# Expert FFN phase: first expert's weight load and hi/lo split moved into the routing block, with list, transpose, output and weighting steps reordered on PE, ACT and DVE

A Trainium2 kernel in raw Bass, reviewed for correctness before it was run.

## The reference

~~~python
import numpy as np
import jax
import jax.numpy as jnp
def _softmax(x, axis=-1):
    return jax.nn.softmax(x, axis=axis)
def _gelu(x):
    return jax.nn.gelu(x, approximate=True)
def _silu(x):
    return jax.nn.silu(x)
def _sigmoid(x):
    return jax.nn.sigmoid(x)
def _layernorm(x, axis=-1, eps=1e-05):
    m = jnp.mean(x, axis=axis, keepdims=True)
    v = jnp.var(x, axis=axis, keepdims=True)
    return (x - m) / jnp.sqrt(v + eps)
def _scatter_add(tgt, idx, src, axis=0):
    return tgt.at[idx].add(src)
def _segment_sum(src, seg, n):
    return jax.ops.segment_sum(src, seg, n)
kernel_name = 'mk_xattn_ffn_d1_seqx_r2_af06b2'
def setup_inputs(seed: int=0):
    np.random.seed(seed)
    _w = jnp.asarray
    def _rec_inputs():
        import jax
        import jax.numpy as jnp
        _rk = jax.random.key(seed)
        x = 7.22e-05 + 1 * jax.random.normal(jax.random.fold_in(_rk, 1), (16, 512, 512), jnp.float32)
        _lenS = 512 - jax.random.randint(jax.random.fold_in(_rk, 7), (16,), 0, max(1, 512 // 4) + 1, jnp.int32)
        _lenS2 = 512 - jax.random.randint(jax.random.fold_in(_rk, 8), (16,), 0, max(1, 512 // 4) + 1, jnp.int32)
        _ctx_1024P = jax.random.normal(jax.random.fold_in(_rk, 11), (16, 16, 512), jnp.float32)
        _ctx_1024c = jax.random.dirichlet(jax.random.fold_in(_rk, 511), 0.3 * jnp.ones((16,), jnp.float32), (16, 512))
        _ctx_1024t = jnp.einsum('bsk,bkd->bsd', _ctx_1024c, _ctx_1024P)
        _ctx_1024t = _ctx_1024t * jax.lax.rsqrt(jnp.mean(jnp.square(_ctx_1024t)) + 1e-12) * 0.953939
        ctx_1024 = 4.13588e-05 + 0.999923 * (_ctx_1024t + 0.3 * jax.random.normal(jax.random.fold_in(_rk, 611), (16, 512, 512), jnp.float32))
        _validS = jnp.arange(512)[None, :] < _lenS[:, None]
        _validS2 = jnp.arange(512)[None, :] < _lenS2[:, None]
        _causal = jnp.tril(jnp.ones((512, 512), dtype=bool))
        mask_Bx1x1xS2_if1 = jnp.where(jnp.ones((16, 1, 1, 512), dtype=bool), 1, 0).astype(jnp.int32)
        return (x, ctx_1024, mask_Bx1x1xS2_if1)
    x, ctx_1024, mask_Bx1x1xS2_if1 = _rec_inputs()
    def _L0_xattn_setup():
        import jax, jax.numpy as jnp
        import numpy as np
        import math
        D_MODEL = 512
        H = 16
        D_K = D_MODEL // H
        def _split_heads(x, B):
            return x.reshape(B, -1, H, D_K).transpose(0, 2, 1, 3)
        key = jax.random.key(seed)
        ks = jax.random.split(key, 12)
        B, S = (4, 1024)
        scale = 1.0 / math.sqrt(D_MODEL)
        inp = {'q': jax.random.normal(ks[0], (B, S, D_MODEL), jnp.float32), 'k': jax.random.normal(ks[1], (B, S, D_MODEL), jnp.float32), 'v': jax.random.normal(ks[2], (B, S, D_MODEL), jnp.float32), 'mask': jnp.ones((B, 1, 1, S), jnp.int32), 'wq': jax.random.normal(ks[3], (D_MODEL, D_MODEL), jnp.float32) * scale, 'bq': jax.random.normal(ks[4], (D_MODEL,), jnp.float32) * scale, 'wk': jax.random.normal(ks[5], (D_MODEL, D_MODEL), jnp.float32) * scale, 'bk': jax.random.normal(ks[6], (D_MODEL,), jnp.float32) * scale, 'wv': jax.random.normal(ks[7], (D_MODEL, D_MODEL), jnp.float32) * scale, 'bv': jax.random.normal(ks[8], (D_MODEL,), jnp.float32) * scale, 'wo': jax.random.normal(ks[9], (D_MODEL, D_MODEL), jnp.float32) * scale, 'bo': jax.random.normal(ks[10], (D_MODEL,), jnp.float32) * scale}
        return inp
    _L0_xattn_all = _L0_xattn_setup()
    _L0_xattn_in = {k: v for k, v in _L0_xattn_all.items() if k in ('wq', 'bq', 'wk', 'bk', 'wv', 'bv', 'wo', 'bo')}
    del _L0_xattn_all
    def _L0_ffn_setup():
        import jax, jax.numpy as jnp
        import numpy as np
        B, T, C, H, E = (4, 1024, 512, 1024, 8)
        CAPACITY_FACTOR = 1.0
        key = jax.random.key(seed)
        ks = jax.random.split(key, 5)
        scale = 0.02
        return {'x': jax.random.normal(ks[0], (B, T, C), dtype=jnp.float32), 'Wg': jax.random.normal(ks[1], (E, C), dtype=jnp.float32) * scale, 'W1': jax.random.normal(ks[2], (E, H, C), dtype=jnp.float32) * scale, 'W2': jax.random.normal(ks[3], (E, C, H), dtype=jnp.float32) * scale, 'W3': jax.random.normal(ks[4], (E, H, C), dtype=jnp.float32) * scale}
    _L0_ffn_all = _L0_ffn_setup()
    _L0_ffn_in = {k: v for k, v in _L0_ffn_all.items() if k in ('Wg', 'W1', 'W2', 'W3')}
    del _L0_ffn_all
    return {'x': x, 'ctx_1024': ctx_1024, 'mask_Bx1x1xS2_if1': mask_Bx1x1xS2_if1, 'L0_xattn_wq': _L0_xattn_in['wq'], 'L0_xattn_bq': _L0_xattn_in['bq'], 'L0_xattn_wk': _L0_xattn_in['wk'], 'L0_xattn_bk': _L0_xattn_in['bk'], 'L0_xattn_wv': _L0_xattn_in['wv'], 'L0_xattn_bv': _L0_xattn_in['bv'], 'L0_xattn_wo': _L0_xattn_in['wo'], 'L0_xattn_bo': _L0_xattn_in['bo'], 'L0_ffn_Wg': _L0_ffn_in['Wg'], 'L0_ffn_W1': _L0_ffn_in['W1'], 'L0_ffn_W2': _L0_ffn_in['W2'], 'L0_ffn_W3': _L0_ffn_in['W3']}
def reference(x, ctx_1024, mask_Bx1x1xS2_if1, L0_xattn_wq, L0_xattn_bq, L0_xattn_wk, L0_xattn_bk, L0_xattn_wv, L0_xattn_bv, L0_xattn_wo, L0_xattn_bo, L0_ffn_Wg, L0_ffn_W1, L0_ffn_W2, L0_ffn_W3):
    import jax
    import jax.numpy as jnp
    def _L0_xattn_ref(q, k, v, mask, wq, bq, wk, bk, wv, bv, wo, bo):
        import jax, jax.numpy as jnp
        import numpy as np
        import math
        D_MODEL = 512
        H = 16
        D_K = D_MODEL // H
        def _split_heads(x, B):
            return x.reshape(B, -1, H, D_K).transpose(0, 2, 1, 3)
        B = q.shape[0]
        qh = _split_heads(q @ wq.T + bq, B)
        kh = _split_heads(k @ wk.T + bk, B)
        vh = _split_heads(v @ wv.T + bv, B)
        scores = jnp.einsum('bhqd,bhkd->bhqk', qh, kh) / math.sqrt(D_K)
        scores = jnp.where(mask == 0, jnp.float32(-1000000000.0), scores)
        attn = jax.nn.softmax(scores, axis=-1)
        out = jnp.einsum('bhqk,bhkd->bhqd', attn, vh)
        out = out.transpose(0, 2, 1, 3).reshape(B, -1, D_MODEL)
        return out @ wo.T + bo
    def _L0_ffn_ref(x, Wg, W1, W2, W3):
        import jax, jax.numpy as jnp
        import numpy as np
        B, T, C, H, E = (4, 1024, 512, 1024, 8)
        CAPACITY_FACTOR = 1.0
        b, t, c = x.shape
        e = Wg.shape[0]
        n = b * t
        capacity = max(1, int(CAPACITY_FACTOR * n / e))
        x_flat = x.reshape(n, c)
        scores = (x_flat @ Wg.T).T
        top_vals, token_idx = jax.lax.top_k(scores, capacity)
        token_w = jax.nn.softmax(top_vals, axis=-1)
        xg = x_flat[token_idx]
        h = jax.nn.silu(jnp.einsum('eic,ehc->eih', xg, W1)) * jnp.einsum('eic,ehc->eih', xg, W3)
        y = jnp.einsum('eih,ech->eic', h, W2) * token_w[..., None]
        out = jnp.zeros_like(x_flat).at[token_idx.reshape(-1)].add(y.reshape(-1, c))
        return out.reshape(b, t, c)
    x = x + _L0_xattn_ref(_layernorm(x, axis=-1), ctx_1024, ctx_1024, mask_Bx1x1xS2_if1, L0_xattn_wq, L0_xattn_bq, L0_xattn_wk, L0_xattn_bk, L0_xattn_wv, L0_xattn_bv, L0_xattn_wo, L0_xattn_bo)
    x = x + _L0_ffn_ref(_layernorm(x, axis=-1), L0_ffn_Wg, L0_ffn_W1, L0_ffn_W2, L0_ffn_W3)
    return x
_drawn_inputs = setup_inputs
def setup_inputs(seed=0):
    import zlib
    import numpy as np
    out = dict(_drawn_inputs(seed))
    spreads = {}
    factors = {'L0_xattn_bq': 6.792,
     'L0_xattn_bk': 8.0,
     'L0_ffn_Wg': 8.0,
     'L0_ffn_W1': 8.0,
     'L0_ffn_W2': 8.0,
     'L0_ffn_W3': 8.0}
    for name, (base, spread) in spreads.items():
        noise = np.random.default_rng([zlib.crc32(name.encode()), seed]).standard_normal(out[name].shape)
        drawn = base * np.exp(spread * noise) if base else spread * noise
        out[name] = jnp.asarray(drawn.astype(out[name].dtype))
    for name, factor in factors.items():
        out[name] = (out[name] * factor).astype(out[name].dtype)
    return out
~~~

## The kernel before

This version passed the check below.

Parts that the change does not touch are left out, as marked.

~~~python
from contextlib import ExitStack
import numpy as np
import concourse.bass as bass
from concourse import mybir
F32 = mybir.dt.float32
F32R = mybir.dt.float32r
BF16 = mybir.dt.bfloat16
I32 = mybir.dt.int32
U32 = mybir.dt.uint32
ALU = mybir.AluOpType
ACT = mybir.ActivationFunctionType
AX_X = mybir.AxisListType.X
P = 128
EPS = 1e-5
MASKED = -1e9
POOL_INIT = 5
def high_part(value):
    bits = np.float32(value).view(np.uint32) & np.uint32(0xFFFFF000)
    return float(bits.view(np.float32))
def over_batches(eng, batches, body):
    body(0, True, False)
    with eng.Fori(1, batches - 1) as b:
        body(b, False, False)
    body(batches - 1, False, True)
def attention(nc, x, ctxT, mask, wT, bq, bk, bv, bo, wgT, out, xn_dram, router_dram, q_parts, k_parts):
    B, S, D = x.shape
    H, DK = 16, 32
    CT = D // P
    KT = S // P
    HG = P // DK
    NG = H // HG
    QW = S // 2
    QT = QW // P
    UNITS = NG * 2
    E = wgT.shape[2]
    SCALE = float(DK) ** -0.5
    MASK_HI = high_part(MASKED / SCALE)
    MASK_LO = float(np.float32(MASKED / SCALE)) - MASK_HI
    ROWS_MASK = 3 * DK
    ROWS_MAX = ROWS_MASK + 2
    ROWS = ROWS_MAX + 2
    MX_ROWS = 16 * 2
    with ExitStack() as ctx:
        def sb(name, shape, dt=F32):
            return ctx.enter_context(nc.sbuf_tensor(name, shape, dt))
        def psum(name, shape):
            return ctx.enter_context(nc.psum_tensor(name, shape, F32))
        def sem(name):
            return ctx.enter_context(nc.semaphore(name))
# ... lines 50 to 141 left out
        JOBS = [
# ... lines 143 to 151 left out
        WEIGHT_ORDER = "kqvo"
        OF_BATCH_BEFORE = ("o", "rt", "rs")
        OF_BATCH_AFTER = [("lt", t) for t in range(KT)] + [(kind, t) for t in range(3) for kind in "kq"] + [("v", 0)]
        PROLOGUE = OF_BATCH_AFTER
        EPILOGUE = [("o", t) for t in range(KT)] + [(k, t) for t in range(KT) for k in ("rt", "rs")]
        PER_BATCH = sum(len(place) for slot in JOBS for place in slot)
        JOBS_END = PER_BATCH * B - len(EPILOGUE)
# ... lines 159 to 204 left out
        def _(sp):
# ... lines 206 to 209 left out
            def load_x(b):
                sp.dma_start(tok[:, :, :], x[bass.ds(b, 1)].rearrange("o (t p) d -> p (o t) d", p=P)).then_inc(x_in, 16)
            def load_keep(b):
                sp.dma_start(keep[:, :].bitcast(I32), mask[bass.ds(b, 1), :].broadcast_to([P, S])).then_inc(keep_in, 16)
            def load_ctx(b, t):
                sp.dma_start(ctx_f[:, t % 2, :], rows(ctxT, b, t)).then_inc(ctx_in[t % 2], 16)
            def load_residual(b):
                sp.dma_start(tok2[:, :, :], x[bass.ds(b, 1)].rearrange("o (t p) d -> p (o t) d", p=P)).then_inc(xres_in, 16)
            def spill_q(g, t):
                sp.wait_ge(q_hi_done, g + 1)
# ... lines 220 to 246 left out
            def store_xn(b):
                sp.wait_ge(xn2, KT * (b + 1))
                sp.dma_start(xn_dram[bass.ds(b, 1)].rearrange("o (t p) d -> p (o t) d", p=P), tok2[:, :, :]).then_inc(xn2_out, 16)
            def store_router(b, t):
                sp.wait_ge(rscore_done, KT * b + t + 1)
                sp.dma_start(router_dram[bass.ds(b, 1), :, t * P:(t + 1) * P].rearrange("o e p -> e (o p)"), rscore[:, :]).then_inc(rscore_out, 16)
            load_x(0)
            load_ctx(0, 0)
# ... lines 255 to 260 left out
            for n, name in enumerate(WEIGHT_ORDER):
                if n >= 2:
                    sp.wait_ge(w_lo_done, n - 1)
                sp.dma_start(w_f[:, n % 2], wT[name].rearrange("(c p) d -> p c d", p=P)).then_inc(w_in[n % 2], 16)
                if n < 2:
                    sp.wait_ge(ctx_lo_done, n + 1)
# ... lines 267 to 339 left out
        def _(pe):
# ... lines 341 to 434 left out
            pe.wait_ge(pool_init, POOL_INIT)
            pe.wait_ge(w_lo_done, 4)
            for n, (kind, t) in enumerate(PROLOGUE):
                job(-1, kind, t, ps_job[n % 2], read_out(-1, *PROLOGUE[n - 2]) if n >= 2 else None)
# ... lines 439 to 502 left out
        def _(act):
            def read(b, kind, t, bank, done):
# ... lines 505 to 509 left out
                elif kind == "k":
                    act.wait_ge(k_f_done, g + 1)
                    nc.scalar.activation(k_st[:, 0, :], k_st[:, 1, :].bitcast(F32), ACT.Copy).then_inc(k_hi_done, 1)
                elif kind == "v":
                    act.wait_ge(job_done, done)
                    need(act, av_done, KT * (UNITS * (b + (1 if t == 0 else 0)) - 1) + t + 1)
                    nc.scalar.activation(v[:, t, :], bank[:, :], ACT.Copy).then_inc(v_done, 1)
                elif kind == "lt":
                    act.wait_ge(job_done, done)
                    nc.scalar.activation(xT_hi[:, :, t * P:(t + 1) * P], bank[:, :].rearrange("p (c q) -> p c q", c=CT), ACT.Copy).then_inc(xT_hi_done, 1)
                elif kind == "rt":
                    act.wait_ge(job_done, done)
                    if t == 0 and not (isinstance(b, int) and b >= B - 1):
                        act.wait_ge(ctx_lo_done, CT * (b + 2))
                    nc.scalar.activation(xnT, bank[:, :], ACT.Copy).then_inc(xnT_done, 1)
            def split_ctx(b, t, uses):
                act.wait_ge(ctx_in[t % 2], 16 * (2 * b + t // 2 + 1))
                if uses is not None:
                    act.wait_ge(job_done, uses)
                nc.scalar.activation(ctx_hi[:, t, :], ctx_f[:, t % 2, :], ACT.Copy).then_inc(ctx_hi_done, 1)
            def split_w(n, name):
                act.wait_ge(w_in[n % 2], 16 * (n // 2 + 1))
                nc.scalar.activation(w_hi[name][:, :, :], w_f[:, n % 2], ACT.Copy).then_inc(w_hi_done, 1)
            def exponentials(unit, kt):
                act.wait_ge(sc_exp, KT * unit + kt + 1)
# ... lines 535 to 581 left out
        def _(dve):
            def read(b, kind, t, bank, done):
                if kind == "q":
# ... lines 585 to 587 left out
                    nc.vector.scalar_tensor_tensor(out=q_st[:, 1, :], in0=bank[:, :], scalar=b_q[:, t:t + 1], in1=q_st[:, 0, :].bitcast(F32),
                                                   op0=ALU.add, op1=ALU.subtract).then_inc(q_lo_done, 1)
                elif kind == "k":
                    g = group(b, t)
# ... lines 592 to 611 left out
                elif kind == "lt":
                    dve.wait_ge(xT_hi_done, KT * (b + 1) + t + 1)
                    s = slice(t * P, (t + 1) * P)
                    nc.vector.tensor_tensor(out=xT_lo[:, :, s], in0=bank[:, :].rearrange("p (c q) -> p c q", c=CT),
                                            in1=xT_hi[:, :, s].bitcast(F32), op=ALU.subtract).then_inc(xT_lo_done, 1)
            def keep_from_mask(b):
                dve.wait_ge(keep_in, 16 * (b + 1))
# ... lines 619 to 628 left out
            def split_maxima(unit):
# ... lines 630 to 633 left out
                nc.vector.tensor_tensor(out=mx_lo, in0=ps_max[0:HG, 0, 0:QW], in1=mx_hi.bitcast(F32),
                                        op=ALU.subtract).then_inc(mx_split, 1)
            def normalise(unit, av_bank):
                dve.wait_ge(sum_done, unit + 1)
# ... lines 638 to 641 left out
            def output_lo(unit, u):
                g, q = u // 2, slice((u % 2) * QW, (u % 2 + 1) * QW)
                dve.wait_ge(at_hi_done, unit + 1)
                nc.vector.scalar_tensor_tensor(out=at_lo[:, g, q], in0=at_f[:, :], scalar=b_v[:, g:g + 1], in1=at_hi[:, g, q].bitcast(F32),
                                               op0=ALU.add, op1=ALU.subtract).then_inc(at_lo_done, 1)
            def statistics(b, tiles=range(KT)):
                dve.wait_ge(x_in, 16 * (b + 1))
# ... lines 649 to 654 left out
            def apply_norm(tokens, which, done, tiles=range(KT)):
                for t in tiles:
                    nc.vector.tensor_scalar(out=tokens[:, t, :], in0=tokens[:, t, :], scalar1=mv[:, which, t, 0:1], scalar2=rstd[:, which, t:t + 1],
                                            op0=ALU.subtract, op1=ALU.mult).then_inc(done, 1)
            dve.wait_ge(consts_in, 5 * 16)
            dve.wait_ge(pool_init, POOL_INIT)
# ... lines 661 to 666 left out
            for n, name in enumerate(WEIGHT_ORDER):
                dve.wait_ge(w_hi_done, n + 1)
                nc.vector.tensor_tensor(out=w_lo[name][:, :, :], in0=w_f[:, n % 2], in1=w_hi[name][:, :, :].bitcast(F32),
                                        op=ALU.subtract).then_inc(w_lo_done, 1)
                if n == 1:
                    dve.wait_ge(rstd1, 2)
# ... lines 673 to 737 left out
        @block.gpsimd
        def _(pool):
            def inverse_sigma(which, stats_done, count, done, made):
                pool.wait_ge(stats_done, count)
                nc.gpsimd.tensor_tensor(out=rstd[:, which, :], in0=mv[:, which, :, 1], in1=eps[:, :], op=ALU.add).then_inc(done, 1)
                pool.wait_ge(done, made + 1)
                nc.gpsimd.tensor_tensor(out=rstd[:, which, :], in0=rstd[:, which, :], in1=half[:, :], op=ALU.pow).then_inc(done, 1)
            def ctx_rest(b, t):
                pool.wait_ge(ctx_hi_done, CT * b + t + 1)
                nc.gpsimd.tensor_tensor(out=ctx_lo[:, t, :], in0=ctx_f[:, t % 2, :], in1=ctx_hi[:, t, :].bitcast(F32),
                                        op=ALU.subtract).then_inc(ctx_lo_done, 1)
            def k_rest(g):
                pool.wait_ge(k_hi_done, g + 1)
                nc.gpsimd.tensor_tensor(out=k_st[:, 1, :], in0=k_st[:, 1, :].bitcast(F32), in1=k_st[:, 0, :].bitcast(F32), op=ALU.subtract).then_inc(k_lo_done, 1)
            def residual_bias(b, t):
                pool.wait_ge(xres_in, 16 * (b + 1))
                nc.gpsimd.tensor_tensor(out=tok2[:, t, :], in0=tok2[:, t, :], in1=bo_row[:, :], op=ALU.add).then_inc(xres_b, 1)
            def add_up(unit, step):
                pool.wait_ge(exp_done, KT * unit + step + 2)
                if step == 0:
                    need(pool, sum_done, unit)
                else:
                    pool.wait_ge(psumk_done, 3 * unit + step)
                nc.gpsimd.tensor_tensor(out=psumk[:, :, :], in0=probs[:, 0] if step == 0 else psumk[:, :, :], in1=probs[:, step + 1],
                                        op=ALU.add).then_inc(psumk_done, 1)
            nc.gpsimd.memset(ident[:, :], 0.0).then_inc(pool_zero, 1)
            nc.gpsimd.memset(masked[:, :], MASK_HI).then_inc(pool_zero, 1)
            nc.gpsimd.memset(half[:, :], -0.5).then_inc(pool_init, 1)
            nc.gpsimd.memset(eps[:, :], EPS).then_inc(pool_init, 1)
            nc.gpsimd.memset(ones[:, :], 1.0).then_inc(pool_init, 1)
            pool.wait_ge(pool_zero, 2)
            nc.gpsimd.affine_select(out=ident[:, :], in_=ident[:, :], compare_op=ALU.not_equal, fill=1.0, base=0,
                                    pattern=[[-1, P]], channel_multiplier=1).then_inc(pool_init, 1)
# ... lines 771 to 773 left out
            for t in range(CT):
                ctx_rest(0, t)
            pool.wait_ge(consts_in, 5 * 16)
            for g in range(3):
                k_rest(g)
# ... lines 779 to 822 left out
def experts(nc, xn_dram, router_dram, weights, consts, out):
    T, D = xn_dram.shape
    ROWS, S = router_dram.shape
    E, CHUNKS, _, _ = weights.shape
    CAP = T // E
    TILES = T // P
    TB = S // P
    B = ROWS // E
    CT = D // P
    H = 1024
    HALF = CAP // 2
    HT = H // P
    CAPT = CAP // P
    HTT = CAPT // 2
    PARTS = 5
    GROUP = TILES // 4
    BITS = 31
    with ExitStack() as ctx:
        def sb(name, shape, dt=F32):
            return ctx.enter_context(nc.sbuf_tensor(name, shape, dt))
        def sem(name):
            return ctx.enter_context(nc.semaphore(name))
        tables = sb("tables", [P, 4 * P + TILES + 1])
        same, before, ident, numbers = (tables[:, i * P:(i + 1) * P] for i in range(4))
        tile_ids = tables[:, 4 * P:4 * P + TILES]
        row_id = tables[:, 4 * P + TILES:4 * P + TILES + 1]
        numbers_b = sb("numbers_b", [P, P], BF16)
        loT = sb("loT", [P, B, TB, E], BF16)
        hiT = sb("hiT", [P, B, TB, E], BF16)
        wT = [sb(f"wT{i}", [P, B, TB, E], BF16) for i in range(3)]
        with ExitStack() as rctx:
            def rsb(name, shape, dt=F32):
                return rctx.enter_context(nc.sbuf_tensor(name, shape, dt))
            sc = rsb("sc", [P, S])
            work = rsb("work", [P, S])
            ones = rsb("r_ones", [P, S])
            sel = rsb("sel", [P, S])
            eq = rsb("eq", [P, S])
            rank = rsb("rank", [P, S])
            ex = rsb("ex", [P, S])
# ... lines 863 to 878 left out
            ps_tot = rctx.enter_context(nc.psum_tensor("ps_tot", [P, 512], F32))
            ps_a = rctx.enter_context(nc.psum_tensor("ps_a", [P, 512], F32))
            ps_t = [rctx.enter_context(nc.psum_tensor(f"ps_t{i}", [P, TB, P], F32)) for i in range(3)]
            def rsem(name):
                return rctx.enter_context(nc.semaphore(name))
# ... lines 884 to 888 left out
            bit_done = rsem("bit_done")
            asks, answers = rsem("asks"), rsem("answers")
            max_ready, ex_done = rsem("max_ready"), rsem("ex_done")
            lists_ready, listsT = rsem("lists_ready"), rsem("listsT")
            block = rctx.enter_context(nc.Block())
            @block.sync
            def _(sp):
                sp.dma_start(sc[:, :], router_dram).then_inc(r_in, 16)
                sp.dma_start(tables[:, :], consts).then_inc(r_in, 16)
            @block.tensor
            def _(pe):
                pe.wait_ge(r_in, 32)
                pe.wait_ge(count_done, 1)
                nc.tensor.matmul(ps_tot[:, 0:1], same, count[:, :], start=True, stop=True).then_inc(total_done, 1)
                with pe.Fori(1, BITS + 1) as i:
                    pe.wait_ge(count_done, i + 1)
                    nc.tensor.matmul(ps_tot[:, 0:1], same, count[:, :], start=True, stop=True).then_inc(total_done, 1)
                pe.wait_ge(asks, 1)
                nc.tensor.matmul(ps_a[:, 0:1], same, stat[:, 0:1], start=True, stop=True)
# ... lines 908 to 913 left out
                pe.wait_ge(asks, 4)
                nc.tensor.matmul(ps_a[:, 0:1], same, stat[:, 5:6], start=True, stop=True).then_inc(answers, 1)
                for k, src in enumerate((lo, hi, w)):
                    pe.wait_ge(lists_ready, k + 1)
                    for c in range(TB):
                        last = nc.tensor.matmul(ps_t[k][:, c, :], src[:, c * P:(c + 1) * P], ident, is_transpose=True, start=True, stop=True)
                    last.then_inc(listsT, 1)
            @block.scalar
            def _(act):
                act.wait_ge(max_ready, 1)
                nc.scalar.activation(ex[:, :], sc[:, :], ACT.Exp, bias=stat[:, 4:5]).then_inc(ex_done, 1)
            @block.vector
            def _(dve):
                steps = [0]
                def link(ins):
                    steps[0] += 1
                    ins.then_inc(link_s, 1)
                    dve.wait_ge(link_s, steps[0])
                nc.vector.memset(ones[:, :], 1.0)
                nc.vector.memset(top[:, :], 0.0)
                nc.vector.memset(bit[:, :], 1 << (BITS - 1))
# ... lines 935 to 965 left out
                link(nc.vector.tensor_scalar(out=stat[:, 3:4], in0=ps_a[:, 0:1], scalar1=-1.0, scalar2=float(CAP), op0=ALU.mult, op1=ALU.add))
                link(nc.vector.tensor_tensor(out=stat[:, 3:4], in0=stat[:, 3:4], in1=ps_a[:, 1:2], op=ALU.subtract))
                link(nc.vector.scalar_tensor_tensor(out=eq[:, :], in0=rank[:, :], scalar=stat[:, 3:4], in1=eq[:, :], op0=ALU.is_le, op1=ALU.mult))
                link(nc.vector.tensor_tensor(out=sel[:, :], in0=sel[:, :], in1=eq[:, :], op=ALU.add))
# ... lines 970 to 997 left out
                dve.wait_ge(listsT, 3)
                nc.vector.tensor_copy(by_token(loT[:, :, :, :]), ps_t[0][:, :, :].rearrange("p c (b e) -> p c b e", e=E))
                nc.vector.tensor_copy(by_token(hiT[:, :, :, :]), ps_t[1][:, :, :].rearrange("p c (b e) -> p c b e", e=E))
                rest = wrest[:, :, :].rearrange("p c (b e) -> p c b e", e=E)
                link(nc.vector.tensor_copy(rest, ps_t[2][:, :, :].rearrange("p c (b e) -> p c b e", e=E)))
                for i in range(3):
                    link(nc.vector.tensor_copy(by_token(wT[i][:, :, :, :]), rest))
                    if i < 2:
                        link(nc.vector.tensor_tensor(out=rest, in0=rest, in1=by_token(wT[i][:, :, :, :]), op=ALU.subtract))
        w_stage = sb("w_stage", [P, 2, 4 * 512])
        w_hi = [sb(f"ew{k}_hi", [P, 4, 512], F32R) for k in range(CHUNKS)]
        w_lo = [sb(f"ew{k}_lo", [P, 4, 512], F32R) for k in range(CHUNKS)]
        xg = sb("xg", [P, HTT, D])
        xT_hi = sb("exT_hi", [P, CT, HALF], F32R)
        xT_lo = sb("exT_lo", [P, CT, HALF], F32R)
        silu = sb("silu", [P, 2, HALF])
        g_f = sb("g_f", [P, 2, HALF])
        g_hi = sb("g_hi", [P, HT, HALF], F32R)
        g_lo = sb("g_lo", [P, HT, HALF], F32R)
        y = sb("y", [P, HTT, D])
        onehot = sb("onehot", [P, 2, GROUP, P], BF16)
# ... lines 1019 to 1023 left out
        w_next = sb("w_next", [P, CAPT])
        w_now = sb("w_now", [P, CAPT])
        w_sum = sb("w_sum", [P, CAPT])
        def psum(name, shape):
            return ctx.enter_context(nc.psum_tensor(name, shape, F32))
        ps_h = [[psum(f"ps_h{i}{j}", [P, HALF]) for j in range(2)] for i in range(2)]
        ps_y = [psum(f"ps_y{i}", [P, D]) for i in range(2)]
        ps_x = psum("ps_x", [P, CT, P])
        ps_l = psum("ps_l", [P, 512])
        w_in = [sem(f"ew_in{i}") for i in range(2)]
        w_hi_done, w_lo_done = sem("ew_hi_done"), sem("ew_lo_done")
        has_done = sem("has_done")
        payload_done = sem("payload_done")
        onehot_done = sem("onehot_done")
        list_step = sem("list_step")
        lists_done = sem("lists_done")
        idx_done = sem("idx_done")
        wsum_done = sem("wsum_done")
        wnext_done = sem("wnext_done")
        now_done = sem("now_done")
        gathered = [sem(f"gathered{i}") for i in range(HTT)]
        xT_done = sem("xT_done")
        xThi_done, xTlo_done = sem("xThi_done"), sem("xTlo_done")
        h_done = sem("h_done")
        silu_done, g_f_done = sem("silu_done"), sem("g_f_done")
        g_hi_done, g_lo_done = sem("g_hi_done"), sem("g_lo_done")
        y_done = sem("y_done")
        y_ready = sem("y_ready")
        scattered = sem("scattered")
        pool_waited = sem("pool_waited")
        block = ctx.enter_context(nc.Block())
        def over_experts(eng, body):
            body(0, True, False)
            with eng.Fori(1, E - 1) as e:
                body(e, False, False)
            body(E - 1, False, True)
        def need(eng, s, value):
            if not (isinstance(value, int) and value <= 0):
                eng.wait_ge(s, value)
        @block.sync
        def _(sp):
            def load(e, k):
                sp.dma_start(w_stage[:, k % 2, :], weights[bass.ds(e, 1), k].rearrange("o p n -> p (o n)")).then_inc(w_in[k % 2], 16)
            for k in range(CHUNKS):
                if k >= 2:
                    sp.wait_ge(w_lo_done, k - 1)
                load(0, k)
            def body(e, first, last):
                if not last:
                    for k in range(CHUNKS):
                        sp.wait_ge(w_lo_done, CHUNKS * (e + 1) + k - 1)
                        load(e + 1, k)
            over_experts(sp, body)
        @block.tensor
        def _(pe):
            def transpose_tile(e, i):
                n = CAPT * e + i
                pe.wait_ge(gathered[i % HTT], 16 * (2 * e + i // HTT + 1))
                need(pe, xTlo_done, n)
                for c in range(CT):
                    last = nc.tensor.matmul(ps_x[:, c, :], xg[:, i % HTT, c * P:(c + 1) * P], ident, is_transpose=True, start=True, stop=True)
                last.then_inc(xT_done, 1)
            def hidden(e, half, ht):
                n = 2 * HT * e + HT * half + ht
                if half == 0 and ht % 4 == 0:
                    pe.wait_ge(w_lo_done, CHUNKS * e + (2 if ht == 0 else 4))
                if ht == 0:
                    pe.wait_ge(xTlo_done, CAPT * e + HTT * (half + 1))
                need(pe, g_f_done, n - 1)
                f = slice((ht % 4) * P, (ht % 4 + 1) * P)
                for j in range(2):
                    k = 2 * (ht // 4) + j
                    for c in range(CT):
                        for i, (l, r) in enumerate(((w_hi[k], xT_hi), (w_hi[k], xT_lo), (w_lo[k], xT_hi))):
                            last = nc.tensor.matmul(ps_h[ht % 2][j][:, :], l[:, c, f], r[:, c, :], start=(c == 0 and i == 0),
                                                    stop=(c == CT - 1 and i == 2))
                last.then_inc(h_done, 1)
            def output(e, half, t):
                n = CAPT * e + HTT * half + t
                if half == 0 and t == 0:
                    pe.wait_ge(w_lo_done, CHUNKS * e + CHUNKS)
                if t == 0:
                    pe.wait_ge(g_lo_done, 2 * HT * e + HT * (half + 1))
                need(pe, y_ready, n - 1)
                s = slice(t * P, (t + 1) * P)
                for ht in range(HT):
                    k, f = 4 + ht // 4, ht % 4
                    for i, (l, r) in enumerate(((g_hi, w_hi[k]), (g_hi, w_lo[k]), (g_lo, w_hi[k]))):
                        last = nc.tensor.matmul(ps_y[t % 2][:, :], l[:, ht, s], r[:, f, :], start=(ht == 0 and i == 0),
                                                stop=(ht == HT - 1 and i == 2))
                last.then_inc(y_done, 1)
            def list_part(e, q):
                pe.wait_ge(onehot_done, 4 * e + q + 1)
                if q == 0:
                    pe.wait_ge(payload_done, 5 * e + 5)
                    need(pe, lists_done, e)
                for t in range(GROUP):
# ... lines 1121 to 1123 left out
                last.then_inc(list_step, 1)
            for q in range(4):
                list_part(0, q)
            for i in range(HTT):
                transpose_tile(0, i)
            def body(e, first, last):
                for half in range(2):
                    for ht in range(HT):
                        hidden(e, half, ht)
                        if half == 0 and not last and ht in (2, 3, 4, 5):
                            list_part(e + 1, ht - 2)
                    for t in range(HTT):
                        output(e, half, t)
                        if half == 0:
                            transpose_tile(e, HTT + t)
                        elif not last:
                            transpose_tile(e + 1, t)
            over_experts(pe, body)
        @block.scalar
        def _(act):
            def split_w(e, k):
                act.wait_ge(w_in[k % 2], 16 * (CHUNKS // 2 * e + k // 2 + 1))
                if k < 4:
                    need(act, h_done, 2 * HT * e - HT + (4 if k < 2 else 8) if not (isinstance(e, int) and e == 0) else 0)
                else:
                    need(act, y_done, CAPT * e)
                nc.scalar.activation(w_hi[k][:, :, :], w_stage[:, k % 2, :].rearrange("p (c n) -> p c n", c=4), ACT.Copy).then_inc(w_hi_done, 1)
            def tile_hi(e, i):
                s = slice((i % HTT) * P, (i % HTT + 1) * P)
                act.wait_ge(xT_done, CAPT * e + i + 1)
                nc.scalar.activation(xT_hi[:, :, s], ps_x[:, :, :], ACT.Copy).then_inc(xThi_done, 1)
            def gate(e, half, ht):
                n = 2 * HT * e + HT * half + ht
                act.wait_ge(h_done, n + 1)
                need(act, g_f_done, n - 1)
                nc.scalar.activation(silu[:, ht % 2, :], ps_h[ht % 2][0][:, :], ACT.Silu).then_inc(silu_done, 1)
            def hidden_hi(e, half, ht):
                n = 2 * HT * e + HT * half + ht
                act.wait_ge(g_f_done, n + 1)
                nc.scalar.activation(g_hi[:, ht, :], g_f[:, ht % 2, :], ACT.Copy).then_inc(g_hi_done, 1)
            for k in range(4):
                split_w(0, k)
            for i in range(HTT):
                tile_hi(0, i)
            def body(e, first, last):
                for half in range(2):
                    for ht in range(HT):
                        gate(e, half, ht)
                        if ht == 0:
                            need(act, y_done, CAPT * e + HTT * half)
                        hidden_hi(e, half, ht)
                        if half == 0 and ht in (1, 2):
                            split_w(e, 3 + ht)
                        if half == 1 and ht in (4, 5) and not last:
                            split_w(e + 1, ht - 4)
                    for t in range(HTT):
                        if half == 0:
                            tile_hi(e, HTT + t)
                        elif not last:
                            if t in (0, 1):
                                split_w(e + 1, 2 + t)
                            tile_hi(e + 1, t)
            over_experts(act, body)
        @block.vector
        def _(dve):
            def split_w(e, k):
                dve.wait_ge(w_hi_done, CHUNKS * e + k + 1)
                nc.vector.tensor_tensor(out=w_lo[k][:, :, :], in0=w_stage[:, k % 2, :].rearrange("p (c n) -> p c n", c=4),
                                        in1=w_hi[k][:, :, :].bitcast(F32), op=ALU.subtract).then_inc(w_lo_done, 1)
            def tile_lo(e, i):
                s = slice((i % HTT) * P, (i % HTT + 1) * P)
                dve.wait_ge(xThi_done, CAPT * e + i + 1)
                nc.vector.tensor_tensor(out=xT_lo[:, :, s], in0=ps_x[:, :, :], in1=xT_hi[:, :, s].bitcast(F32),
                                        op=ALU.subtract).then_inc(xTlo_done, 1)
            def gated(e, half, ht):
                n = 2 * HT * e + HT * half + ht
                dve.wait_ge(silu_done, n + 1)
                need(dve, g_hi_done, n - 1)
                nc.vector.tensor_tensor(out=g_f[:, ht % 2, :], in0=ps_h[ht % 2][1][:, :], in1=silu[:, ht % 2, :], op=ALU.mult).then_inc(g_f_done, 1)
            def hidden_lo(e, half, ht):
                n = 2 * HT * e + HT * half + ht
                dve.wait_ge(g_hi_done, n + 1)
                nc.vector.tensor_tensor(out=g_lo[:, ht, :], in0=g_f[:, ht % 2, :], in1=g_hi[:, ht, :].bitcast(F32),
                                        op=ALU.subtract).then_inc(g_lo_done, 1)
            def weigh(e, half, t):
                n = CAPT * e + HTT * half + t
                dve.wait_ge(y_done, n + 1)
# ... lines 1211 to 1216 left out
            def make_payload(e):
                def over(t):
                    return t.rearrange("p b c e -> p (b c) e")[:, :, bass.ds(e, 1)].broadcast_to([P, TILES, CAPT])
                need(dve, list_step, 4 * e)
                nc.vector.tensor_tensor(out=has_hi[:, :, :], in0=over(hiT[:, :, :, :]),
# ... lines 1222 to 1227 left out
                for i in range(3):
                    nc.vector.tensor_tensor(out=payload[:, :, 2 + i, :], in0=has_hi[:, :, :], in1=over(wT[i][:, :, :, :]), op=ALU.mult).then_inc(payload_done, 1)
            def make_onehot(e, q):
                need(dve, list_step, 4 * e + q - 1)
                lo_q = loT[:, :, :, :].rearrange("p b c e -> p (b c) e")[:, q * GROUP:(q + 1) * GROUP, bass.ds(e, 1)].broadcast_to([P, GROUP, P])
                nc.vector.tensor_tensor(out=onehot[:, q % 2, :, :], in0=lo_q,
                                        in1=numbers_b[:, :].rearrange("p (o j) -> p o j", o=1).broadcast_to([P, GROUP, P]),
# ... lines 1235 to 1247 left out
            def take_lists(e):
                dve.wait_ge(wnext_done, e + 1)
                need(dve, scattered, 16 * CAPT * e)
                nc.vector.tensor_copy(idx_out[:, :], idx_in[:, :]).then_inc(now_done, 1)
                nc.vector.tensor_copy(w_now[:, :], w_next[:, :]).then_inc(now_done, 1)
            make_payload(0)
            for q in range(4):
                make_onehot(0, q)
            read_lists(0)
            for k in range(4):
                split_w(0, k)
            for i in range(HTT):
                tile_lo(0, i)
            def body(e, first, last):
                for half in range(2):
                    for ht in range(HT):
                        gated(e, half, ht)
                        hidden_lo(e, half, ht)
                        if half == 0:
                            if ht == 0:
                                take_lists(e)
                            if ht in (1, 2):
                                split_w(e, 3 + ht)
                            if not last:
                                if ht == 0:
                                    make_payload(e + 1)
                                    make_onehot(e + 1, 0)
                                if ht in (1, 2, 3):
                                    make_onehot(e + 1, ht)
                                if ht == 6:
                                    read_lists(e + 1)
                        elif ht in (4, 5) and not last:
                            split_w(e + 1, ht - 4)
                    for t in range(HTT):
                        weigh(e, half, t)
                        if half == 0:
                            tile_lo(e, HTT + t)
                        elif not last:
                            if t in (0, 1):
                                split_w(e + 1, 2 + t)
                            tile_lo(e + 1, t)
            over_experts(dve, body)
        @block.gpsimd
        def _(pool):
            def gather(e, i):
                pool.wait_ge(idx_done, e + 1)
                need(pool, xT_done, CAPT * e + i - HTT + 1)
                pool.sem_inc(pool_waited, 1)
                pool.indirect_dma_start(out=xg[:, i % HTT, :], out_offset=None, in_=xn_dram,
                                        in_offset=bass.IndirectOffsetOnAxis(ap=idx_in[:, i:i + 1], axis=0)).then_inc(gathered[i % HTT], 16)
            def scatter(e, i):
                n = CAPT * e + i
                pool.wait_ge(now_done, 2 * e + 2)
                need(pool, scattered, 16 * n)
                pool.wait_ge(y_ready, n + 1)
                pool.sem_inc(pool_waited, 1)
                pool.indirect_dma_start(out=out, out_offset=bass.IndirectOffsetOnAxis(ap=idx_out[:, i:i + 1], axis=0), in_=y[:, i % HTT, :],
                                        in_offset=None, compute_op=ALU.add).then_inc(scattered, 16)
            for i in range(HTT):
                gather(0, i)
            def body(e, first, last):
# ... lines 1309 to 1315 left out
                for i in range(HTT):
                    scatter(e, HTT + i)
            over_experts(pool, body)
            pool.wait_ge(scattered, 16 * CAPT * E)
def program(nc, x, ctx, mask, wq, wk, wv, wo, bq, bk, bv, bo, wg, weights, consts, out):
    B, S, D = x.shape
    E = wg.shape[2]
    xn = nc.dram_tensor("normed", [B * S, D], F32, kind="Internal").ap()
    router = nc.dram_tensor("router", [B * E, S], F32, kind="Internal").ap()
    q_parts, k_parts = (nc.dram_tensor(n, [D // P, P, 2, S], F32, kind="Internal").ap() for n in ("q_parts", "k_parts"))
# ... lines 1326 to 1328 left out
def kernel(x, ctx_1024, mask_Bx1x1xS2_if1, L0_xattn_wq, L0_xattn_bq, L0_xattn_wk, L0_xattn_bk, L0_xattn_wv, L0_xattn_bv,
# ... lines 1330 to 1343 left out
    B, S, D = x.shape
    w1, w3, w2 = chunks_in(host(L0_ffn_W1)), chunks_in(host(L0_ffn_W3)), chunks_out(host(L0_ffn_W2))
    wg = host(L0_ffn_Wg)
    E = wg.shape[0]
# ... lines 1348 to 1365 left out
    args = [nc.dram_tensor(n, a.shape, mybir.dt.from_np(a.dtype), kind="ExternalInput").ap() for n, a in arrays.items()]
    out = nc.dram_tensor("out", x.shape, F32, kind="ExternalOutput").ap()
# ... lines 1368 to 1370 left out
~~~

## The change

The change hides the first expert's weight preparation behind the routing work. All six chunks of expert 0 are loaded and split in the first block, with SP loading, ScalarE rounding the high parts and the otherwise idle GpSimd producing the low parts. In the expert loop the one-hot and list work moves later. Each tile transpose and its hi/lo split now go ahead of the matching output and weighting step. The output matmuls wait for `g_lo` one hidden tile at a time instead of for the whole half.

~~~diff
--- before.py
+++ after.py
@@ -849,8 +849,17 @@
         numbers_b = sb("numbers_b", [P, P], BF16)
         loT = sb("loT", [P, B, TB, E], BF16)
         hiT = sb("hiT", [P, B, TB, E], BF16)
         wT = [sb(f"wT{i}", [P, B, TB, E], BF16) for i in range(3)]
+        w_stage = sb("w_stage", [P, 2, 4 * 512])
+        w_hi = [sb(f"ew{k}_hi", [P, 4, 512], F32R) for k in range(CHUNKS)]
+        w_lo = [sb(f"ew{k}_lo", [P, 4, 512], F32R) for k in range(CHUNKS)]
+        w_in = [sem(f"ew_in{i}") for i in range(2)]
+        w_hi_done, w_lo_done = sem("ew_hi_done"), sem("ew_lo_done")
+        def load_w(sp, e, k):
+            if not (isinstance(e, int) and CHUNKS * e + k < 2):
+                sp.wait_ge(w_lo_done, CHUNKS * e + k - 1)
+            sp.dma_start(w_stage[:, k % 2, :], weights[bass.ds(e, 1), k].rearrange("o p n -> p (o n)")).then_inc(w_in[k % 2], 16)
         with ExitStack() as rctx:
             def rsb(name, shape, dt=F32):
                 return rctx.enter_context(nc.sbuf_tensor(name, shape, dt))
             sc = rsb("sc", [P, S])
@@ -894,8 +903,10 @@
             @block.sync
             def _(sp):
                 sp.dma_start(sc[:, :], router_dram).then_inc(r_in, 16)
                 sp.dma_start(tables[:, :], consts).then_inc(r_in, 16)
+                for k in range(CHUNKS):
+                    load_w(sp, 0, k)
             @block.tensor
             def _(pe):
                 pe.wait_ge(r_in, 32)
                 pe.wait_ge(count_done, 1)
@@ -919,10 +930,19 @@
                         last = nc.tensor.matmul(ps_t[k][:, c, :], src[:, c * P:(c + 1) * P], ident, is_transpose=True, start=True, stop=True)
                     last.then_inc(listsT, 1)
             @block.scalar
             def _(act):
+                for k in range(CHUNKS):
+                    act.wait_ge(w_in[k % 2], 16 * (k // 2 + 1))
+                    nc.scalar.activation(w_hi[k][:, :, :], w_stage[:, k % 2, :].rearrange("p (c n) -> p c n", c=4), ACT.Copy).then_inc(w_hi_done, 1)
                 act.wait_ge(max_ready, 1)
                 nc.scalar.activation(ex[:, :], sc[:, :], ACT.Exp, bias=stat[:, 4:5]).then_inc(ex_done, 1)
+            @block.gpsimd
+            def _(pool):
+                for k in range(CHUNKS):
+                    pool.wait_ge(w_hi_done, k + 1)
+                    nc.gpsimd.tensor_tensor(out=w_lo[k][:, :, :], in0=w_stage[:, k % 2, :].rearrange("p (c n) -> p c n", c=4),
+                                            in1=w_hi[k][:, :, :].bitcast(F32), op=ALU.subtract).then_inc(w_lo_done, 1)
             @block.vector
             def _(dve):
                 steps = [0]
                 def link(ins):
@@ -1003,11 +1023,8 @@
                 for i in range(3):
                     link(nc.vector.tensor_copy(by_token(wT[i][:, :, :, :]), rest))
                     if i < 2:
                         link(nc.vector.tensor_tensor(out=rest, in0=rest, in1=by_token(wT[i][:, :, :, :]), op=ALU.subtract))
-        w_stage = sb("w_stage", [P, 2, 4 * 512])
-        w_hi = [sb(f"ew{k}_hi", [P, 4, 512], F32R) for k in range(CHUNKS)]
-        w_lo = [sb(f"ew{k}_lo", [P, 4, 512], F32R) for k in range(CHUNKS)]
         xg = sb("xg", [P, HTT, D])
         xT_hi = sb("exT_hi", [P, CT, HALF], F32R)
         xT_lo = sb("exT_lo", [P, CT, HALF], F32R)
         silu = sb("silu", [P, 2, HALF])
@@ -1029,10 +1046,8 @@
         ps_h = [[psum(f"ps_h{i}{j}", [P, HALF]) for j in range(2)] for i in range(2)]
         ps_y = [psum(f"ps_y{i}", [P, D]) for i in range(2)]
         ps_x = psum("ps_x", [P, CT, P])
         ps_l = psum("ps_l", [P, 512])
-        w_in = [sem(f"ew_in{i}") for i in range(2)]
-        w_hi_done, w_lo_done = sem("ew_hi_done"), sem("ew_lo_done")
         has_done = sem("has_done")
         payload_done = sem("payload_done")
         onehot_done = sem("onehot_done")
         list_step = sem("list_step")
@@ -1061,19 +1076,12 @@
             if not (isinstance(value, int) and value <= 0):
                 eng.wait_ge(s, value)
         @block.sync
         def _(sp):
-            def load(e, k):
-                sp.dma_start(w_stage[:, k % 2, :], weights[bass.ds(e, 1), k].rearrange("o p n -> p (o n)")).then_inc(w_in[k % 2], 16)
-            for k in range(CHUNKS):
-                if k >= 2:
-                    sp.wait_ge(w_lo_done, k - 1)
-                load(0, k)
             def body(e, first, last):
                 if not last:
                     for k in range(CHUNKS):
-                        sp.wait_ge(w_lo_done, CHUNKS * (e + 1) + k - 1)
-                        load(e + 1, k)
+                        load_w(sp, e + 1, k)
             over_experts(sp, body)
         @block.tensor
         def _(pe):
             def transpose_tile(e, i):
@@ -1101,14 +1109,14 @@
             def output(e, half, t):
                 n = CAPT * e + HTT * half + t
                 if half == 0 and t == 0:
                     pe.wait_ge(w_lo_done, CHUNKS * e + CHUNKS)
-                if t == 0:
-                    pe.wait_ge(g_lo_done, 2 * HT * e + HT * (half + 1))
                 need(pe, y_ready, n - 1)
                 s = slice(t * P, (t + 1) * P)
                 for ht in range(HT):
                     k, f = 4 + ht // 4, ht % 4
+                    if t == 0:
+                        pe.wait_ge(g_lo_done, 2 * HT * e + HT * half + ht + 1)
                     for i, (l, r) in enumerate(((g_hi, w_hi[k]), (g_hi, w_lo[k]), (g_lo, w_hi[k]))):
                         last = nc.tensor.matmul(ps_y[t % 2][:, :], l[:, ht, s], r[:, f, :], start=(ht == 0 and i == 0),
                                                 stop=(ht == HT - 1 and i == 2))
                 last.then_inc(y_done, 1)
@@ -1129,23 +1137,23 @@
             def body(e, first, last):
                 for half in range(2):
                     for ht in range(HT):
                         hidden(e, half, ht)
-                        if half == 0 and not last and ht in (2, 3, 4, 5):
-                            list_part(e + 1, ht - 2)
+                        if half == 0 and not last and ht in (3, 4, 5, 6):
+                            list_part(e + 1, ht - 3)
                     for t in range(HTT):
-                        output(e, half, t)
                         if half == 0:
                             transpose_tile(e, HTT + t)
                         elif not last:
                             transpose_tile(e + 1, t)
+                        output(e, half, t)
             over_experts(pe, body)
         @block.scalar
         def _(act):
             def split_w(e, k):
                 act.wait_ge(w_in[k % 2], 16 * (CHUNKS // 2 * e + k // 2 + 1))
                 if k < 4:
-                    need(act, h_done, 2 * HT * e - HT + (4 if k < 2 else 8) if not (isinstance(e, int) and e == 0) else 0)
+                    act.wait_ge(h_done, 2 * HT * e - HT + (4 if k < 2 else 8))
                 else:
                     need(act, y_done, CAPT * e)
                 nc.scalar.activation(w_hi[k][:, :, :], w_stage[:, k % 2, :].rearrange("p (c n) -> p c n", c=4), ACT.Copy).then_inc(w_hi_done, 1)
             def tile_hi(e, i):
@@ -1160,10 +1168,8 @@
             def hidden_hi(e, half, ht):
                 n = 2 * HT * e + HT * half + ht
                 act.wait_ge(g_f_done, n + 1)
                 nc.scalar.activation(g_hi[:, ht, :], g_f[:, ht % 2, :], ACT.Copy).then_inc(g_hi_done, 1)
-            for k in range(4):
-                split_w(0, k)
             for i in range(HTT):
                 tile_hi(0, i)
             def body(e, first, last):
                 for half in range(2):
@@ -1171,19 +1177,19 @@
                         gate(e, half, ht)
                         if ht == 0:
                             need(act, y_done, CAPT * e + HTT * half)
                         hidden_hi(e, half, ht)
-                        if half == 0 and ht in (1, 2):
+                        if half == 0 and not first and ht in (1, 2):
                             split_w(e, 3 + ht)
                         if half == 1 and ht in (4, 5) and not last:
                             split_w(e + 1, ht - 4)
                     for t in range(HTT):
                         if half == 0:
                             tile_hi(e, HTT + t)
                         elif not last:
+                            tile_hi(e + 1, t)
                             if t in (0, 1):
                                 split_w(e + 1, 2 + t)
-                            tile_hi(e + 1, t)
             over_experts(act, body)
         @block.vector
         def _(dve):
             def split_w(e, k):
@@ -1253,10 +1259,8 @@
             make_payload(0)
             for q in range(4):
                 make_onehot(0, q)
             read_lists(0)
-            for k in range(4):
-                split_w(0, k)
             for i in range(HTT):
                 tile_lo(0, i)
             def body(e, first, last):
                 for half in range(2):
@@ -1265,28 +1269,27 @@
                         hidden_lo(e, half, ht)
                         if half == 0:
                             if ht == 0:
                                 take_lists(e)
-                            if ht in (1, 2):
+                            if not first and ht in (1, 2):
                                 split_w(e, 3 + ht)
                             if not last:
                                 if ht == 0:
                                     make_payload(e + 1)
-                                    make_onehot(e + 1, 0)
-                                if ht in (1, 2, 3):
-                                    make_onehot(e + 1, ht)
-                                if ht == 6:
+                                if ht in (1, 2, 4, 5):
+                                    make_onehot(e + 1, ht - 1 if ht < 3 else ht - 2)
+                                if ht == 7:
                                     read_lists(e + 1)
                         elif ht in (4, 5) and not last:
                             split_w(e + 1, ht - 4)
                     for t in range(HTT):
-                        weigh(e, half, t)
                         if half == 0:
                             tile_lo(e, HTT + t)
                         elif not last:
+                            tile_lo(e + 1, t)
                             if t in (0, 1):
                                 split_w(e + 1, 2 + t)
-                            tile_lo(e + 1, t)
+                        weigh(e, half, t)
             over_experts(dve, body)
         @block.gpsimd
         def _(pool):
             def gather(e, i):
~~~

## The check

The check is the build for the chip, then a run in the instruction-level simulator with its race detector on. The run must end, and the outputs must be finite and agree with the reference within bounds. The ways it can end:

A. it passes
B. a data race: two accesses to the same memory (SBUF, PSUM or DRAM) that nothing orders, a PSUM bank conflict among them
C. a semaphore race: a wait that different increments can meet, or an increment or clear that is not ordered with a wait and can change what the wait sees
D. deadlock or hang: instructions wait on each other for ever, whether the build finds the cycle, the simulator stops, or the run times out
E. NaN or inf turns up in an output or on the way
F. wrong values: finite, but they differ from the reference by more than the check allows
G. a read of memory that was never written or still holds another tile's data, or an access out of bounds
H. the build refuses the kernel: no space, an operand or instruction that the hardware rules do not allow, or a check of the builder such as low-precision accumulation
I. the chip stops the program with an error

## The review, before the run

Sizes: E=8, CHUNKS=6, HT=8, HTT=4, CAPT=8, TILES=64.

**Expert 0 weights, block 1.**
- `load_w(sp, 0, k)` skips its wait for k=0,1. For k=2..5 it waits `w_lo_done` ≥ k-1, so the GpSimd subtraction that last read that `w_stage` slot has finished.
- ACT read the slot earlier, which `w_hi_done` ≥ k+1 on GpSimd orders.
- `w_in[k % 2]` has one DMA in flight at a time. ACT waits for 16, 16, 32, 32, 48, 48.
- SP→ACT→Pool→SP has no cycle. ACT reaches `max_ready` after six splits, and none of them needs DVE or PE.

**Hand-over to block 2.**
- Both counters stand at 6. ACT and DVE skip chunks 4 and 5 under `not first`, and the prologue splits are gone, so no chunk is counted twice.
- `load_w(sp, 1, 0)` waits for 5 and `load_w(sp, 1, 1)` for 6, the right slot releases.
- PE waits for 2, 4 and 6 on expert 0.
- `w_lo_done` changes producer from Pool to DVE. DVE's first increment needs `w_hi_done` ≥ 7. That split follows `h_done` ≥ 12, behind `output(0,0,0)` with its wait for 6. No DVE increment can stand in for a Pool one, even without the block barrier.

**Reuse of `w_hi`/`w_lo`.** For e≥1, ACT waits `h_done` ≥ 16e-4 (k<2) or 16e (k=2,3), the last hidden tiles of expert e-1. Chunks 4 and 5 wait `y_done` ≥ 8e. DVE follows ACT.

**List path.**
- One-hots 0..3 are now made at DVE ht=1,2,4,5, and PE consumes them after hidden 3,4,5,6.
- One-hot 2 needs part 0, after hidden 3. One-hot 3 needs part 1, after hidden 4. Hidden 5 and 6 need only `gated` 3 and 4. No cycle.
- `read_lists` at ht=7 follows part 3.

**Transpose before output (least trusted place).**
- PE runs T(t), O(t); DVE runs tile_lo(t), weigh(t). T(t+1) needs tile_lo(t), and O(t) needs weigh(t-2). No cycle.
- In half 1, ACT runs tile_hi(e+1,t) and then split 2+t, matching DVE. That split's `h_done` ≥ 16(e+1) is already met when PE transposes.
- T(e,4+t) needs gather(e,4+t). It would deadlock if Pool issued that gather after scatter(e,t). The Pool body is partly hidden, but its visible tail and line count fit gathers issued ahead of the scatters.
- T(e+1,t) needs only scatters of half 0 before its gather.
- `xT_hi` is overwritten only after `xT_done`, and ACT has already seen `h_done` for ht=7. `ps_x` is protected by `need(pe, xTlo_done, n)`.

**Finer `g_lo` wait.** At t=0, tile ht waits 16e+8·half+ht+1 before its matmuls. Tiles t≥1 follow all eight waits. `g_hi` is overwritten only after `y_done` ≥ 8e+4·half. The group's `ps_y` bank receives no other group meanwhile; transposes use `ps_x`.

**Space.** The weight tensors take 16+48+48 = 112 KiB. With about 8 KiB of tables and the 2 KiB routing tiles, block 1 stays well below the roughly 208 KiB the Trainium skill's SBUF page gives as usable. Block 2 has the same total as before. PSUM is unchanged.

**Operands and numerics.** GpSimd touches only SBUF, as the skill's PSUM page requires. It does the same fp32 subtraction that `ctx_rest` already does with a bitcast high part. The arithmetic per element is unchanged.

**Residual doubts.** `read_lists`, `weigh` and part of the Pool body are unseen. Their waits are unchanged, and the reorder depends on them only as traced.

Chances: A 88%, B 3%, C 2%, D 4%, E 0.5%, F 1%, G 0.5%, H 1%, I 0%.

Forecast: A

## The result

The version passed the check.

## Which parts matter

Each of these was run through the same check:

- the change without its part at lines 1007 to 1070 (from `w_stage = sb("w_stage", [P, 2, 4 * 512])`) of the kernel before: was refused by the build ("ValueError: Tensor name 'w_stage' already used (TensorDebugInfo(tensor_name='w_stage', format='NHC', shape=VecI64([128, 2, 2048]))) /   line 1382, in kernel: program(nc, *args, out) /   line 1342, in program: experts(nc, xn, router, weights, consts, out.rearrange("b s d -> (b s) d"))")

## Why

The run ended with matching outputs and no race reported. The reasons below are read from the code. Every slip named is "not run", except the duplicate allocation.

**Stage slots for expert 0.** SP writes `w_stage`, ACT and GpSimd read it. In block 1 ACT waits `act.wait_ge(w_in[k % 2], 16 * (k // 2 + 1))`, GpSimd waits `pool.wait_ge(w_hi_done, k + 1)`, and SP waits `sp.wait_ge(w_lo_done, CHUNKS * e + k - 1)` before reloading a slot. For k=2 that value is 1, so chunk 0's subtraction, the last reader of slot 0, is over. A value one lower would let the load overwrite bytes GpSimd still reads.

**Counters across the two blocks.** Block 1 leaves `w_hi_done` and `w_lo_done` at 6, exactly what block 2 assumes for expert 0. SP then waits 5 and 6 before loading chunks 0 and 1 of expert 1. The guards `not first` on ACT and DVE keep the count at 6. Without ACT's guard, `split_w(0, 4)` would pass its old `w_in` wait of 48 and read slot 0. By then SP may have loaded expert 1's chunk 0 there, so `w_hi[4]` could take the wrong weights and every later `w_hi_done` count would be two too high.

**Change of producer.** GpSimd makes the first six increments of `w_lo_done`, DVE the rest. DVE's first one needs `w_hi_done` ≥ 7. ACT gives that only after `h_done` ≥ 12, on PE behind `output` of half 0 and its wait for 6.

**The plain `h_done` wait.** The line `act.wait_ge(h_done, 2 * HT * e - HT + (4 if k < 2 else 8))` would give -4 at e=0 for k<2. It is reached for k<4 only through `split_w(e + 1, ...)`, so its smallest value is 12.

**Later one-hots.** One-hots 0 to 3 are made after DVE's ht 1, 2, 4 and 5, and PE takes them after hidden tiles 3, 4, 5 and 6. `make_onehot(e + 1, 2)` needs part 0, which PE issues before hidden tile 4. `make_onehot(e + 1, 3)` needs part 1, issued before hidden tile 5. Neither engine waits on a step its partner places later.

**Transposes first.** PE's transpose for t waits `need(pe, xTlo_done, n)`, met by the `tile_lo` before it. DVE now runs `tile_lo` before `weigh`. Had DVE kept `weigh` first, the code would still be ordered but would stall: PE's next transpose would wait for a `tile_lo` behind a `weigh` that needs the current output. New `xT_hi` data lands only after `xT_done`, and PE completes matmuls in program order, so the half's hidden matmuls have read the old data.

**Finer `g_lo` wait.** At t=0 tile ht waits for `2 * HT * e + HT * half + ht + 1`, which counts its own `hidden_lo`. Dropping the `+ 1` would let the matmul read `g_lo[:, ht, s]` before it is written. Later t follow all eight waits on the same engine.

**The part left out.** With the old declarations kept, the build refused: "ValueError: Tensor name 'w_stage' already used". Moving the tensors therefore had to include deleting the later ones. The message names a tensor, so the run does not show what repeated semaphore names would do. The part left out also held the removal of SP's old expert 0 loads, and the run says nothing about ordering.

**Not settled.** No run isolates the guards, the reordering or the finer wait. That transposing first cannot starve depends on GpSimd issuing each gather before the scatter that needs the held-back output; the quoted lines do not show that order, and the passing run carries it.

## On a chip

The pass does not show that the overlap pays on a chip: the Trainium skill's SBUF page says a GpSimd instruction that reads SBUF and a DVE instruction with two SBUF inputs lock each other out of the shared read port, and block 1 now runs such subtractions on GpSimd beside the routing work on DVE. Nothing shown reports a chip run, so time and on-chip behaviour stay open.

## The review in hindsight

The forecast was right. The step that decided it was carrying real counter values over the block boundary: both counters at 6, the next loads waiting for 5 and 6, and the first DVE increment placed behind PE's wait for 6. That closed the double count and the change of producer together. Tracing PE and DVE in lockstep through the swapped transpose, output and weighting steps closed the deadlock suspicion as far as the quoted lines allow, and the review rightly gave its largest failure chance, 4%, to D, the ending that a wrong gather order would bring.

One small gap: it gave the `h_done` thresholds "For e≥1" and noted that the prologue splits are gone, but did not join the two to say why the new unconditional `act.wait_ge` is never reached with e=0, where the value would be -4 for k<2. The calls show it: the prologue `split_w(0, k)` loop is deleted, and in block 2 chunks below 4 are split only for `e + 1`. It also did not mention that the old declarations had to disappear, which is what the one run with a part left out showed for `w_stage`.

## What to carry to other kernels

When an allocation moves to an earlier place, delete the later one: in the run that kept it, the build refused the second tensor of the same name. When a prologue moves into an earlier block, write down each semaphore's value at the boundary and check every later wait and guard against it, above all in the peeled first trip. When steps are swapped on one engine, walk its partners through the same trip and check that nobody waits for a step placed later.
